# Filter part: the next image's load and its normalisation on the Pool engine moved earlier, into the previous image's channel sets

A Trainium2 kernel in raw Bass, reviewed for correctness before it was run.

## The reference

~~~python
import numpy as np
import jax
import jax.numpy as jnp
def _softmax(x, axis=-1):
    return jax.nn.softmax(x, axis=axis)
def _gelu(x):
    return jax.nn.gelu(x, approximate=True)
def _silu(x):
    return jax.nn.silu(x)
def _sigmoid(x):
    return jax.nn.sigmoid(x)
def _layernorm(x, axis=-1, eps=1e-05):
    m = jnp.mean(x, axis=axis, keepdims=True)
    v = jnp.var(x, axis=axis, keepdims=True)
    return (x - m) / jnp.sqrt(v + eps)
def _scatter_add(tgt, idx, src, axis=0):
    return tgt.at[idx].add(src)
def _segment_sum(src, seg, n):
    return jax.ops.segment_sum(src, seg, n)
kernel_name = 'mk_conv_preact_d2_conv_nchw64_r2_ae7098'
def setup_inputs(seed: int=0):
    np.random.seed(seed)
    _w = jnp.asarray
    def _rec_inputs():
        import jax
        import jax.numpy as jnp
        _gk = jax.random.key(seed)
        x = -0.0001329 + 0.9999 * jax.random.normal(jax.random.fold_in(_gk, 1), (32, 32, 96, 96), jnp.float32)
        return x
    x = _rec_inputs()
    def _L0_conv_setup():
        import jax, jax.numpy as jnp
        import numpy as np
        from jax import lax
        E, K = (6, 3)
        def _dwconv(x, w, b):
            y = lax.conv_general_dilated(x, w, window_strides=(1, 1), padding=[(1, 1), (1, 1)], dimension_numbers=('NCHW', 'OIHW', 'NCHW'), feature_group_count=w.shape[0])
            return y + b[None, :, None, None]
        def _gate(x, fc0_w, fc0_b, fc1_w, fc1_b):
            pooled = jnp.max(x, axis=(2, 3)) + jnp.mean(x, axis=(2, 3))
            g = jax.nn.leaky_relu(pooled @ fc1_w.T + fc1_b, 0.2)
            noise = jax.nn.softplus(pooled @ fc0_w.T + fc0_b)
            nz = (noise - noise.mean(axis=1, keepdims=True)) / jnp.std(noise, axis=1, ddof=1, keepdims=True)
            _, idx = lax.top_k(g + nz, K)
            b_rows = jnp.arange(g.shape[0])[:, None]
            mask = jnp.zeros_like(g).at[b_rows, idx].set(1.0)
            logits = jnp.where(mask > 0, g, -jnp.inf)
            return jax.nn.softmax(logits, axis=1)
        key = jax.random.key(seed)
        ks = jax.random.split(key, 9)
        B, C, H, W = (32, 32, 96, 96)
        return {'x': jax.random.normal(ks[0], (B, C, H, W), jnp.float32), 'fc0_w': jax.random.normal(ks[1], (E, C), jnp.float32) * 0.1, 'fc0_b': jax.random.normal(ks[2], (E,), jnp.float32) * 0.1, 'fc1_w': jax.random.normal(ks[3], (E, C), jnp.float32) * 0.1, 'fc1_b': jax.random.normal(ks[4], (E,), jnp.float32) * 0.1, 'w1': jax.random.normal(ks[5], (E, C, 1, 3, 3), jnp.float32) * 0.1, 'b1': jax.random.normal(ks[6], (E, C), jnp.float32) * 0.1, 'w2': jax.random.normal(ks[7], (E, C, 1, 3, 3), jnp.float32) * 0.1, 'b2': jax.random.normal(ks[8], (E, C), jnp.float32) * 0.1}
    _L0_conv_all = _L0_conv_setup()
    _L0_conv_in = {k: v for k, v in _L0_conv_all.items() if k in ('fc0_w', 'fc0_b', 'fc1_w', 'fc1_b', 'w1', 'b1', 'w2', 'b2')}
    del _L0_conv_all
    def _L1_conv_setup():
        import jax, jax.numpy as jnp
        import numpy as np
        P = 8
        def _forward(x, w_in, dw_k, fft_filter, w_out):
            b, c, H, W = x.shape
            x = jnp.einsum('oc,bchw->bohw', w_in, x)
            C2 = x.shape[1]
            xp = x.reshape(b, C2, H // P, P, W // P, P).transpose(0, 1, 2, 4, 3, 5)
            xf = jnp.fft.rfft2(xp.astype(jnp.float32)) * fft_filter
            xp = jnp.fft.irfft2(xf, s=(P, P))
            x = xp.transpose(0, 1, 2, 4, 3, 5).reshape(b, C2, H, W)
            y = jax.lax.conv_general_dilated(x, dw_k, window_strides=(1, 1), padding='SAME', dimension_numbers=('NCHW', 'OIHW', 'NCHW'), feature_group_count=C2)
            hid = C2 // 2
            x1, x2 = (y[:, :hid], y[:, hid:])
            g = jax.nn.gelu(x1, approximate=False) * x2
            return jnp.einsum('oc,bchw->bohw', w_out, g)
        key = jax.random.key(seed)
        k1, k2, k3, k4 = jax.random.split(key, 4)
        dim, hidden = (32, 85)
        h2 = hidden * 2
        x = jax.random.normal(k1, (4, dim, 128, 128), dtype=jnp.float32)
        w_in = jax.random.normal(k2, (h2, dim), dtype=jnp.float32) * 0.02
        dw_k = jax.random.normal(k3, (h2, 1, 3, 3), dtype=jnp.float32) * 0.02
        fft_filter = jnp.ones((h2, 1, 1, P, P // 2 + 1), dtype=jnp.float32)
        w_out = jax.random.normal(k4, (dim, hidden), dtype=jnp.float32) * 0.02
        return {'x': x, 'w_in': w_in, 'dw_k': dw_k, 'fft_filter': fft_filter, 'w_out': w_out}
    _L1_conv_all = _L1_conv_setup()
    _L1_conv_in = {k: v for k, v in _L1_conv_all.items() if k in ('w_in', 'dw_k', 'fft_filter', 'w_out')}
    del _L1_conv_all
    return {'x': x, 'L0_conv_fc0_w': _L0_conv_in['fc0_w'], 'L0_conv_fc0_b': _L0_conv_in['fc0_b'], 'L0_conv_fc1_w': _L0_conv_in['fc1_w'], 'L0_conv_fc1_b': _L0_conv_in['fc1_b'], 'L0_conv_w1': _L0_conv_in['w1'], 'L0_conv_b1': _L0_conv_in['b1'], 'L0_conv_w2': _L0_conv_in['w2'], 'L0_conv_b2': _L0_conv_in['b2'], 'L1_conv_w_in': _L1_conv_in['w_in'], 'L1_conv_dw_k': _L1_conv_in['dw_k'], 'L1_conv_fft_filter': _L1_conv_in['fft_filter'], 'L1_conv_w_out': _L1_conv_in['w_out']}
def reference(x, L0_conv_fc0_w, L0_conv_fc0_b, L0_conv_fc1_w, L0_conv_fc1_b, L0_conv_w1, L0_conv_b1, L0_conv_w2, L0_conv_b2, L1_conv_w_in, L1_conv_dw_k, L1_conv_fft_filter, L1_conv_w_out):
    import jax
    import jax.numpy as jnp
    def _L0_conv_ref(x, fc0_w, fc0_b, fc1_w, fc1_b, w1, b1, w2, b2):
        import jax, jax.numpy as jnp
        import numpy as np
        from jax import lax
        E, K = (6, 3)
        def _dwconv(x, w, b):
            y = lax.conv_general_dilated(x, w, window_strides=(1, 1), padding=[(1, 1), (1, 1)], dimension_numbers=('NCHW', 'OIHW', 'NCHW'), feature_group_count=w.shape[0])
            return y + b[None, :, None, None]
        def _gate(x, fc0_w, fc0_b, fc1_w, fc1_b):
            pooled = jnp.max(x, axis=(2, 3)) + jnp.mean(x, axis=(2, 3))
            g = jax.nn.leaky_relu(pooled @ fc1_w.T + fc1_b, 0.2)
            noise = jax.nn.softplus(pooled @ fc0_w.T + fc0_b)
            nz = (noise - noise.mean(axis=1, keepdims=True)) / jnp.std(noise, axis=1, ddof=1, keepdims=True)
            _, idx = lax.top_k(g + nz, K)
            b_rows = jnp.arange(g.shape[0])[:, None]
            mask = jnp.zeros_like(g).at[b_rows, idx].set(1.0)
            logits = jnp.where(mask > 0, g, -jnp.inf)
            return jax.nn.softmax(logits, axis=1)
        cof = _gate(x, fc0_w, fc0_b, fc1_w, fc1_b)
        out = jnp.zeros_like(x)
        for e in range(E):
            h = _dwconv(x, w1[e], b1[e])
            h = jax.nn.relu(h)
            h = _dwconv(h, w2[e], b2[e])
            out = out + cof[:, e][:, None, None, None] * h
        return out
    def _L1_conv_ref(x, w_in, dw_k, fft_filter, w_out):
        import jax, jax.numpy as jnp
        import numpy as np
        P = 8
        def _forward(x, w_in, dw_k, fft_filter, w_out):
            b, c, H, W = x.shape
            x = jnp.einsum('oc,bchw->bohw', w_in, x)
            C2 = x.shape[1]
            xp = x.reshape(b, C2, H // P, P, W // P, P).transpose(0, 1, 2, 4, 3, 5)
            xf = jnp.fft.rfft2(xp.astype(jnp.float32)) * fft_filter
            xp = jnp.fft.irfft2(xf, s=(P, P))
            x = xp.transpose(0, 1, 2, 4, 3, 5).reshape(b, C2, H, W)
            y = jax.lax.conv_general_dilated(x, dw_k, window_strides=(1, 1), padding='SAME', dimension_numbers=('NCHW', 'OIHW', 'NCHW'), feature_group_count=C2)
            hid = C2 // 2
            x1, x2 = (y[:, :hid], y[:, hid:])
            g = jax.nn.gelu(x1, approximate=False) * x2
            return jnp.einsum('oc,bchw->bohw', w_out, g)
        return _forward(x, w_in, dw_k, fft_filter, w_out)
    def _gn(v, G=32, eps=1e-05):
        B_, C_, H_, W_ = v.shape
        g = v.reshape(B_, G, C_ // G, H_, W_)
        m = jnp.mean(g, axis=(2, 3, 4), keepdims=True)
        s = jnp.var(g, axis=(2, 3, 4), keepdims=True)
        return ((g - m) / jnp.sqrt(s + eps)).reshape(v.shape)
    def _ln_c(v, eps=1e-06):
        m = jnp.mean(v, axis=1, keepdims=True)
        s = jnp.var(v, axis=1, keepdims=True)
        return (v - m) / jnp.sqrt(s + eps)
    def _ln_t(v, eps=1e-05):
        m = jnp.mean(v, axis=-1, keepdims=True)
        s = jnp.var(v, axis=-1, keepdims=True)
        return (v - m) / jnp.sqrt(s + eps)
    def _to_tokens(v):
        B_, C_, H_, W_ = v.shape
        return v.reshape(B_, C_, H_ * W_).transpose(0, 2, 1)
    def _from_tokens(t, like):
        B_, C_, H_, W_ = like.shape
        return t.transpose(0, 2, 1).reshape(B_, C_, H_, W_)
    x = x + _L0_conv_ref(_gn(x), L0_conv_fc0_w, L0_conv_fc0_b, L0_conv_fc1_w, L0_conv_fc1_b, L0_conv_w1, L0_conv_b1, L0_conv_w2, L0_conv_b2)
    x = x + _L1_conv_ref(_gn(x), L1_conv_w_in, L1_conv_dw_k, L1_conv_fft_filter, L1_conv_w_out)
    return x
_drawn_inputs = setup_inputs
def setup_inputs(seed=0):
    import zlib
    import numpy as np
    out = dict(_drawn_inputs(seed))
    spreads = {'L1_conv_fft_filter': (1.0, 0.6)}
    factors = {'L0_conv_fc0_w': 4.745,
     'L0_conv_fc1_b': 8.0,
     'L0_conv_b1': 4.307,
     'L1_conv_w_in': 8.0,
     'L1_conv_dw_k': 8.0,
     'L1_conv_w_out': 8.0}
    for name, (base, spread) in spreads.items():
        noise = np.random.default_rng([zlib.crc32(name.encode()), seed]).standard_normal(out[name].shape)
        drawn = base * np.exp(spread * noise) if base else spread * noise
        out[name] = jnp.asarray(drawn.astype(out[name].dtype))
    for name, factor in factors.items():
        out[name] = (out[name] * factor).astype(out[name].dtype)
    return out
~~~

## The kernel before

This version passed the check below.

Parts that the change does not touch are left out, as marked.

~~~python
from contextlib import ExitStack
import numpy as np
import concourse.bass as bass
from concourse import mybir
F32 = mybir.dt.float32
I32 = mybir.dt.int32
ALU = mybir.AluOpType
ACT = mybir.ActivationFunctionType
AX = mybir.AxisListType
P = 128
B, C, H, W = 32, 32, 96, 96
E, K = 6, 3
IMG = P // C
G = B // IMG
PX = H * W
WP = W + 2
TAPS = [(dy, dx) for dy in range(3) for dx in range(3)]
NT = len(TAPS)
GN_EPS = 1e-5
NBLK = 3
RO = H // NBLK
RH = RO + 2
RI = RO + 4
Q = 4
J = C // Q
GB = 2
NGRP = B // GB
NSET = B * J
GJ = GB * J
KX = 3 * RI
# ... lines 31 to 33 left out
XF = C * NBLK * WP
NXIN = 2
JH = J // 2
# ... lines 37 to 58 left out
def constant_rows():
# ... lines 60 to 73 left out
    return np.tile(v.reshape(12, 1, NBLK * WP), (1, C, 1)).reshape(12, XF).astype(np.float32)
# ... lines 75 to 80 left out
GATE = ["msum", "mean", "d", "dsum", "dd", "dv", "vsum", "veps", "mx",
# ... lines 82 to 87 left out
NG = len(GATE)
NORM = ["msum", "mean", "d", "dd", "dv", "vsum", "veps", "rstd", "nmr"]
NN = len(NORM)
def experts_part(nc, x, fc0_w, fc0_b, fc1_w, fc1_b, w1, b1, w2, b2, x1, norm2):
# ... lines 92 to 98 left out
    tri_c = inl(np.tile(np.tril(np.ones((E, E)), -1).reshape(1, E, E), (GB, 1, 1)), "lower_first")
    slot_c = inl(np.tile(np.arange(E).reshape(1, E), (GB, 1)), "numbers")
    tab2 = nc.dram_tensor("conv2_tables", [E * RH, T2W], F32, kind="Internal")
# ... lines 102 to 104 left out
    with ExitStack() as ctx:
        def sb(name, shape, dt=F32):
            return ctx.enter_context(nc.sbuf_tensor(name, shape, dt))
        def sem(name):
            return ctx.enter_context(nc.semaphore(name))
# ... lines 110 to 152 left out
        ps1 = ctx.enter_context(nc.psum_tensor("ps1", [P, 4, 512], F32))
        ps2 = ctx.enter_context(nc.psum_tensor("ps2", [P, 2, 512], F32))
        pgA = ctx.enter_context(nc.psum_tensor("pgA", [P, 512], F32))
        pgB = ctx.enter_context(nc.psum_tensor("pgB", [P, 512], F32))
# ... lines 157 to 159 left out
        NUN = NU1 + NU2
# ... lines 161 to 193 left out
        PEG = ["moments", "logits", "rows", "scale", "bias"]
        pe_at = lambda g, name: g * len(PEG) + PEG.index(name) + 1
        NCONST = 4 + E
        NGC = 6 + GB * (2 * Q + 2)
# ... lines 198 to 307 left out
        def _(pool):
            MS = nc.gpsimd.memset
# ... lines 310 to 358 left out
        def _(act):
            A = nc.scalar.activation
# ... lines 361 to 368 left out
            def relu(T, h):
                p, n = 2 * T + h, T // J
                if T % J == 0 and h == 0:
                    act.wait_ge(s_gd, gate_at(n // GB, "sc"))
                if h == 0 and T >= 3:
                    act.wait_ge(s_c2, T - 2)
                act.wait_ge(s_c1, p + 1)
# ... lines 376 to 401 left out
            for T in range(NSET):
                g, u = T // GJ, T % GJ
                if T + 1 < NSET:
                    relu(T + 1, 0)
                    relu(T + 1, 1)
                if g + 1 < NGRP and u == 7:
                    gate_noise(g + 1)
                if g + 1 < NGRP and u == 9:
                    gate_softmax(g + 1)
        @block.tensor
        def _(pe):
            MM = nc.tensor.matmul
# ... lines 414 to 507 left out
            for T in range(NSET):
# ... lines 509 to 511 left out
                if g + 1 < NGRP:
# ... lines 513 to 519 left out
                    if u == 11:
                        biases(g + 1)
                if g > 0 and u == 3:
                    norm_moments(g - 1)
                conv2(T)
            norm_moments(NGRP - 1)
        @block.vector
        def _(dve):
            TS, TT, STT = nc.vector.tensor_scalar, nc.vector.tensor_tensor, nc.vector.scalar_tensor_tensor
            RED, TC = nc.vector.tensor_reduce, nc.vector.tensor_copy
            by_row = lambda t: t.rearrange("p (f r) -> p f r", f=Q)
            spread_q = lambda t: t.unsqueeze(2).broadcast_to([GJ, Q, RO])
            def x_stats(n, a, e):
                dve.wait_ge(s_xr[n % 4], (n // 4 + 1) * 16 * Q)
                if n >= GB and a == 0 and n % GB == 0:
                    dve.wait_ge(s_gp, pe_at(n // GB - 1, "moments"))
                o = n % GB * J
# ... lines 537 to 654 left out
            def x1_aggr(T):
                g = T // GJ
                dve.wait_ge(s_b1, T + 1)
                if g >= 2 and T % GJ == 0:
                    dve.wait_ge(s_np, g - 1)
                nc.vector.bn_aggr(sm1[g % 2][:, T % GJ, :], bn1[:, T % 2, :]).then_inc(s_a1, 1)
# ... lines 661 to 677 left out
            for T in range(NSET):
# ... lines 679 to 705 left out
                if T >= 2:
                    x1_aggr(T - 2)
                if g > 0 and u == 3:
                    norm_moments(g - 1)
                if g > 0 and u == 4:
                    norm_rows(g - 1)
            x1_bn(NSET - 1)
# ... lines 713 to 716 left out
HID = 85
H2 = 2 * HID
T8 = 8
SR = T8
NS = H // SR
NPAIR = W // (2 * T8)
SPX = SR * W
NF = T8 // 2 + 1
NPR = W // T8
NPC = (H // T8) * NPR
NQUAD = 4
NPQ = NPC // NQUAD
PXQ = PX // NQUAD
NV = T8 * T8
NT4 = 44
NCH = 2 * NT4
NCOL = 2 * NCH
NTAPC = NV + 4 * T8 + 4
NPAIRC = NTAPC // 2
SETS = [3, 3, 3, 3, 3, 3, 2, 2]
NSETS = len(SETS)
CUT = [sum(SETS[:s]) for s in range(NSETS + 1)]
SLOTS = max(SETS)
PADR = NPR + 1
PATCHPAD = PADR * PADR
RUN = 4 * SLOTS * PATCHPAD
EDGE = PADR + 1
WSTEP = 4
NW = NPQ // WSTEP
SIDE_SHIFT = [-PADR, PADR, -1, 1]
CORNER_SHIFT = [-PADR - 1, PADR - 1, -PADR + 1, PADR + 1]
def channels_at(h, odd):
    out_half = h ^ odd
    first = NT4 * out_half + odd
    return first, len(range(first, min(NT4 * out_half + NT4, HID), 2))
def cas_table():
    m = np.arange(T8)
    turn = (m[:, None, None, None] * m[None, None, :, None] + m[None, :, None, None] * m[None, None, None, :]) % T8
    a = 2 * np.pi * turn / T8
    return (np.cos(a) + np.sin(a)).reshape(T8, T8, T8 * T8)
def tap_columns():
    cas = cas_table()
    a = np.zeros((NT, NTAPC, T8 * T8))
    def put(q, tap, r, c):
        if 0 <= r < T8 and 0 <= c < T8:
            a[tap, q] = cas[:, :, r * T8 + c].reshape(-1) / (T8 * T8)
    for k, (dy, dx) in enumerate(TAPS):
        for r in range(T8):
            for c in range(T8):
                put(r * T8 + c, k, r + dy - 1, c + dx - 1)
        for m in range(T8):
            q = NV + m
            if dy == 0:
                put(q, k, T8 - 1, m + dx - 1)
            if dy == 2:
                put(q + T8, k, 0, m + dx - 1)
            if dx == 0:
                put(q + 2 * T8, k, m + dy - 1, T8 - 1)
            if dx == 2:
                put(q + 3 * T8, k, m + dy - 1, 0)
        q = NV + 4 * T8
        if (dy, dx) == (0, 0):
            put(q, k, T8 - 1, T8 - 1)
        if (dy, dx) == (2, 0):
            put(q + 1, k, 0, T8 - 1)
        if (dy, dx) == (0, 2):
            put(q + 2, k, T8 - 1, 0)
        if (dy, dx) == (2, 2):
            put(q + 3, k, 0, 0)
    return a.reshape(NT, NTAPC * T8 * T8).astype(np.float32)
def cas_twice():
    c = cas_table().reshape(T8 * T8, T8 * T8).T
    return np.tile(c, (2, 2)).astype(np.float32)
def filter_spread():
    s = np.zeros((T8, NF, T8, T8))
    for u in range(T8):
        for v in range(T8):
            m = (-u) % T8
            if v in (0, T8 // 2):
                s[u, v, u, v] += 0.5
                s[m, v, u, v] += 0.5
            elif v < NF:
                s[u, v, u, v] = 1
            else:
                s[m, T8 - v, u, v] = 1
    return np.tile(s.reshape(T8 * NF, T8 * T8), (1, 2)).astype(np.float32)
def border_select():
    s = np.zeros((T8, T8, T8, T8))
    for m in range(T8):
        s[m, 0, 0, m] = 1
        s[m, 1, T8 - 1, m] = 1
        s[m, 2, m, 0] = 1
        s[m, 3, m, T8 - 1] = 1
    for j, (r, c) in enumerate(((0, 0), (T8 - 1, 0), (0, T8 - 1), (T8 - 1, T8 - 1))):
        s[j, 4, r, c] = 1
    return np.tile(s.reshape(NV, NV), (2, 1)).astype(np.float32)
def filter_part(nc, x1, norm2, w_in, dw_k, filt, w_out, out):
    inl = lambda a, name: nc.inline_tensor(np.ascontiguousarray(a, dtype=np.float32), name=name)
    taps_c = inl(tap_columns(), "tap_columns")
    cas_c = inl(cas_twice(), "hartley")
    spread_c = inl(filter_spread(), "filter_spread")
    select_c = inl(border_select(), "border_select")
    eye_c = inl(np.tile(np.eye(NV), (2, 1)), "eye2")
    x1v = x1.ap().rearrange("g (b c) (q t) -> (g b) q c t", b=IMG, q=NQUAD)
    n2v = norm2.ap().rearrange("g (b c) t -> c (g b) t", b=IMG)
    ov = out.rearrange("n c (q h) w -> n q c (h w)", q=NQUAD)
    with ExitStack() as ctx:
        def sb(name, shape):
            return ctx.enter_context(nc.sbuf_tensor(name, shape, F32))
        def sem(name):
            return ctx.enter_context(nc.semaphore(name))
        tbl = sb("channel_tables", [P, NCH, 2 * NV])
        U = sb("hidden_patches", [P, NCH, NPC])
        gt = sb("gated", [P, NT4, NPC])
        be = [sb(f"border{i}", [P, RUN + 2 * EDGE]) for i in range(2)]
        bd = [sb(f"neighbours{i}", [P, RUN]) for i in range(2)]
        ct = [sb(f"channels_first{i}", [P, 2 * 512]) for i in range(2)]
        gl = [sb(f"gelu{i}", [P, SLOTS * NPC]) for i in range(2)]
        xr = [sb(f"x1_image{i}", [P, PXQ]) for i in range(2)]
        xn = sb("x1_normed", [P, PXQ])
        ident = sb("ident2", [P, NV])
        sel = sb("select", [P, NV])
        wi = sb("w_in_t", [P, NCOL])
        wo = sb("w_out_t", [P, 2, C])
        nrm = sb("norm_scale_bias", [P, B, 2])
        ps = ctx.enter_context(nc.psum_tensor("ps", [P, 8, 512], F32))
        NA = NPAIRC - 1
        ta = [gt[0:NT].rearrange("p a b -> p (a b)")[:, 0:NA * P], gl[0][0:NT, 0:P]]
        mid = U.rearrange("p a b -> p (a b)")[:, 0:NPAIRC * NCOL].rearrange("p (j c) -> p j c", c=NCOL)
        cas_s, fh, w_nat = xn[:, 0:P], xn[:, P:P + NCOL], xn[:, 512:512 + H2]
        k_nat, kT = xn[0:NT, 768:768 + H2], xn[0:NT, 1024:1024 + NCOL]
        fT, spr = xn[0:T8 * NF, 1280:1280 + H2], xn[0:T8 * NF, 1536:1536 + P]
        s_c = sem("tables_loaded")
        s_nw = sem("norm_loaded")
        s_ow = sem("w_out_loaded")
        s_z = sem("zeroed")
        s_k = sem("weights_sorted")
        s_f = sem("filter_spread")
        s_fe = sem("filter_copied")
        s_a = sem("taps_done")
        s_ae = sem("taps_filtered")
        s_x = sem("pixels_done")
        s_xe = [sem(f"pixels_copied{i}") for i in range(2)]
        s_xr = [sem(f"x1_loaded{i}") for i in range(2)]
        s_os = [sem(f"out_stored{i}") for i in range(2)]
        s_xn = sem("x1_normed")
        s_w = sem("w_in_done")
        s_we = [sem(f"w_in_copied{i}") for i in range(2)]
        s_p = sem("border_done")
        s_pe = [sem(f"border_copied{i}") for i in range(2)]
        s_b = [sem(f"neighbours_moved{i}") for i in range(2)]
        s_bc = [sem(f"corners_moved{i}") for i in range(2)]
        s_h = sem("hidden_own_done")
        s_y = sem("hidden_done")
        s_g = sem("gelu_done")
        s_m = sem("gated_done")
        s_t = sem("transposed")
        s_te = [sem(f"transposed_copied{i}") for i in range(2)]
        s_wo = sem("w_out_done")
        s_r = sem("residual_added")
        block = ctx.enter_context(nc.Block())
        NMOVE = 4
        NG = NPAIRC // 2
        GX = ([(slice(2 * j, 2 * (j + min(5, 32 - j)) - 1, 2), j, min(5, 32 - j)) for j in range(0, 32, 5)]
              + [(slice(NV + a, NV + a + 49, 16), 32 + 4 * a, 4) for a in range(4)] + [(slice(NV + 4, NV + 21, 16), 48, 2)])
        NGX = len(GX)
        def need(eng, s, value):
            if value > 0:
                eng.wait_ge(s, value)
        def half(h):
            return slice(NV * h, NV * h + NV)
        def table_columns(e, h):
            cols, _j, _n = GX[e]
            step = h if cols.step == 2 else 8 * h
            return tbl[:, :, cols.start + step:cols.stop + step:cols.step].rearrange("p c q -> p q c")
        def sorted_channels(copy, to, frm):
            for h in range(2):
                for odd in range(2):
                    first, n = channels_at(h, odd)
                    o = to[:, NCH * h:NCH * h + NCH].rearrange("p (y t) -> p y t", y=2)[:, :, odd:odd + 2 * n - 1:2]
                    last = copy(o, frm.rearrange("p (y t) -> p y t", y=2)[:, :, first:first + 2 * n - 1:2])
            return last
        def patches_of(v):
            return v // 3, 4 * (v % 3)
        @block.sync
        def _(sp):
            cdma = lambda o, i: sp.dma_start(o, i).then_inc(s_c, 16)
            def load(n):
                b = n % 2
                need(sp, s_os[b], n // 2 * 16 * NQUAD)
                for q in range(NQUAD):
                    sp.dma_start(xr[b][C * q:C * q + C, :], x1v[n, q]).then_inc(s_xr[b], 16)
            def store(n):
                b = n % 2
                sp.wait_ge(s_r, (n + 1) * NW)
                for q in range(NQUAD):
                    sp.dma_start(ov[n, q], xr[b][C * q:C * q + C, :]).then_inc(s_os[b], 16)
            def move(S):
                b = S % 2
                sp.wait_ge(s_pe[0], S + 1)
                sp.wait_ge(s_pe[1], S + 1)
                need(sp, s_y, 2 * (S - 1))
                for a in range(4):
                    f = EDGE + SIDE_SHIFT[a]
                    sp.dma_start(bd[b][a:P:8, :], be[b][a:P:8, f:f + RUN]).then_inc(s_b[b], 16)
            with nc.allow_non_contiguous_dma(reason="small weight tables, once"):
                cdma(fT, filt.rearrange("o a b u v -> (a b u v) o"))
                cdma(spr, spread_c.ap())
                cdma(k_nat, dw_k.rearrange("o a u v -> (a u v) o"))
                cdma(ta[0], taps_c.ap()[:, 0:NA * P])
                cdma(ta[1], taps_c.ap()[:, NA * P:NPAIRC * P])
                cdma(cas_s, cas_c.ap())
                for q in range(NQUAD):
                    cdma(w_nat[C * q:C * q + C, :], w_in.rearrange("o c -> c o"))
                load(0)
                for q in range(NQUAD):
                    sp.dma_start(nrm[C * q:C * q + C, :, :], n2v).then_inc(s_nw, 16)
                sp.wait_ge(s_z, 1)
                for odd in range(2):
                    for x in range(2):
                        out_half = x ^ odd
                        g = NT4 * out_half
                        n = min(NT4, HID - g)
                        sp.dma_start(wo[NV * x:NV * x + n, odd, :], w_out.rearrange("c o -> o c")[g:g + n, :]).then_inc(s_ow, 16)
            sp.dma_start(sel[:, :], select_c.ap()).then_inc(s_ow, 16)
            sp.dma_start(ident[:, :], eye_c.ap()).then_inc(s_ow, 16)
            load(1)
            for k in range(B):
                for s in range(NSETS):
                    move(NSETS * k + s)
                    if s == 1 and k > 0:
                        store(k - 1)
                    if s == 4 and k > 0 and k + 1 < B:
                        load(k + 1)
            store(B - 1)
            for b in range(2):
                sp.wait_ge(s_os[b], B // 2 * 16 * NQUAD)
        @block.gpsimd
        def _(pool):
            MS = nc.gpsimd.memset
            MS(kT, 0.0)
            MS(wi[:, :], 0.0)
            MS(ct[0][:, :], 0.0)
            MS(ct[1][:, :], 0.0)
            MS(wo[:, :, :], 0.0).then_inc(s_z, 1)
            pool.wait_ge(s_z, 1)
            pool.wait_ge(s_c, 16 * 10)
            sorted_channels(nc.gpsimd.tensor_copy, kT, k_nat)
            sorted_channels(nc.gpsimd.tensor_copy, wi, w_nat).then_inc(s_k, 1)
            for i in range(2):
                MS(be[i][:, :], 0.0)
                MS(bd[i][:, :], 0.0)
            MS(tbl[:, :, NV:2 * NV], 0.0).then_inc(s_z, 1)
            pool.wait_ge(s_nw, 16 * NQUAD)
            pool.wait_ge(s_x, 2 * NGX)
            def move_corners(S):
                b = S % 2
                pool.wait_ge(s_pe[0], S + 1)
                pool.wait_ge(s_pe[1], S + 1)
                need(pool, s_y, 2 * (S - 1))
                for j in range(4):
                    f, r = EDGE + CORNER_SHIFT[j], 8 * j + 4
                    pool.dma_start(bd[b][r:P:NV, :], be[b][r:P:NV, f:f + RUN]).then_inc(s_bc[b], 16)
            for k in range(B):
                pool.wait_ge(s_xr[k % 2], (k // 2 + 1) * 16 * NQUAD)
                need(pool, s_w, 2 * NW * k)
                o = xn.rearrange("p (k c r w) -> p k c r w", k=3, r=T8, c=NPR)
                i = xr[k % 2].rearrange("p (k r c w) -> p k c r w", k=3, r=T8, c=NPR)
                for r in range(3):
                    last = nc.gpsimd.tensor_scalar(o[:, r], i[:, r], nrm[:, k, 0:1], nrm[:, k, 1:2], ALU.mult, ALU.add)
                last.then_inc(s_xn, 1)
                for s in range(NSETS):
                    move_corners(NSETS * k + s)
        def w_in_copy(eng, copy, pair, k, v):
            eng.wait_ge(s_w, 2 * (NW * k + v) + pair + 1)
            o = U.rearrange("p c (q n) -> p q n c", q=NQUAD)[:, 2 * pair:2 * pair + 2, WSTEP * v:WSTEP * v + WSTEP, :]
            i = ps[:, 4 + 2 * pair:6 + 2 * pair, 0:WSTEP * NCH].rearrange("p q (n c) -> p q n c", c=NCH)
            copy(o, i).then_inc(s_we[pair], 1)
        def border_copy(eng, copy, part, S):
            b, n = S % 2, SETS[S % NSETS]
            eng.wait_ge(s_p, S + 1)
            need(eng, s_b[b], S // 2 * NMOVE * 16)
            need(eng, s_bc[b], S // 2 * NMOVE * 16)
            for i in (2 * part, 2 * part + 1):
                o = be[b][:, EDGE:EDGE + RUN].rearrange("p (i u r c) -> p i u r c", i=4, u=SLOTS, r=PADR)
                last = copy(o[:, i, 0:n, 0:NPR, 0:NPR], ps[:, 4 + i, 0:n * NPC].rearrange("p (u r c) -> p u r c", u=n, r=NPR))
            last.then_inc(s_pe[part], 1)
        def transposed_copy(eng, copy, x, k, v):
            j, r = NW * k + v, slice(NV * x, NV * x + NT4)
            eng.wait_ge(s_t, j + 1)
            need(eng, s_wo, j - 1)
            copy(ct[j % 2][r, :], ps[r, 0:2, :].rearrange("p a b -> p (a b)")).then_inc(s_te[x], 1)
        @block.scalar
        def _(act):
            A = nc.scalar.activation
            act.wait_ge(s_z, 2)
            for e in range(NGX):
                act.wait_ge(s_x, 2 * e + 1)
                n = GX[e][2]
                nc.scalar.copy(table_columns(e, 0), ps[:, 2 * (e % 2), 0:n * NCH].rearrange("p (q c) -> p q c", c=NCH)).then_inc(s_xe[0], 1)
            def gelu(S, odd):
                n = SETS[S % NSETS] * NPC
                act.wait_ge(s_y, 2 * S + odd + 1)
                need(act, s_m, 2 * S + odd - 1)
                A(gl[odd][:, 0:n], ps[:, 2 * odd, 0:n], ACT.Gelu).then_inc(s_g, 1)
            for k in range(B + 1):
                for v in range(NW):
                    if k < B:
                        w_in_copy(act, nc.scalar.copy, 0, k, v)
                    if k > 0:
                        transposed_copy(act, nc.scalar.copy, 0, k - 1, v)
                if k < B:
                    border_copy(act, nc.scalar.copy, 0, NSETS * k)
                    border_copy(act, nc.scalar.copy, 0, NSETS * k + 1)
                    for s in range(NSETS):
                        if s + 2 < NSETS:
                            border_copy(act, nc.scalar.copy, 0, NSETS * k + s + 2)
                        gelu(NSETS * k + s, 0)
                        gelu(NSETS * k + s, 1)
        @block.tensor
        def _(pe):
            MM = nc.tensor.matmul
            pe.wait_ge(s_c, 16 * 10)
            MM(ps[:, 0, 0:H2], spr, fT, start=True, stop=True).then_inc(s_f, 1)
            pe.wait_ge(s_k, 1)
            for g in range(NG):
                need(pe, s_ae, g - 3)
                for j in range(2 * g, 2 * g + 2):
                    h, r = divmod(j, NA)
                    o = (j - 2 * g) * NCOL
                    last = MM(ps[:, 4 + g % 4, o:o + NCOL], ta[h][:, r * P:(r + 1) * P], kT, start=True, stop=True)
                last.then_inc(s_a, 1)
            pe.wait_ge(s_ae, NG)
            for e in range(NGX):
                _cols, j, n = GX[e]
                for h in range(2):
                    need(pe, s_xe[h], e - 1)
                    for g in range(2):
                        last = MM(ps[half(g), 2 * (e % 2) + h, 0:n * NCH], cas_s[half(h), half(g)],
                                  mid[half(h), j:j + n, NCH * g:NCH * g + NCH], start=True, stop=True)
                    last.then_inc(s_x, 1)
            def w_in_step(k, v, pair):
                if v == 0 and pair == 0:
                    pe.wait_ge(s_xn, k + 1)
                need(pe, s_we[pair], NW * k + v)
                if k == 0 and v == 0:
                    pe.wait_ge(s_xe[pair], NGX)
                for i in range(WSTEP):
                    for q in (2 * pair, 2 * pair + 1):
                        cq = slice(C * q, C * q + C)
                        for h in range(2):
                            last = MM(ps[half(h), 4 + q, i * NCH:(i + 1) * NCH], xn[cq, (WSTEP * v + i) * NV:(WSTEP * v + i + 1) * NV], wi[cq, NCH * h:NCH * h + NCH],
                                      start=True, stop=True)
                last.then_inc(s_w, 1)
            def border(S):
                k, s = divmod(S, NSETS)
                need(pe, s_pe[0], S)
                need(pe, s_pe[1], S)
                if s == 0:
                    pe.wait_ge(s_we[0], NW * (k + 1))
                    pe.wait_ge(s_we[1], NW * (k + 1))
                for odd in range(2):
                    for m in range(CUT[s], CUT[s + 1]):
                        o = (m - CUT[s]) * NPC
                        for y in range(2):
                            i, j = 2 * odd + y, NT4 * y + 2 * m + odd
                            for h in range(2):
                                last = MM(ps[half(h ^ y), 4 + i, o:o + NPC], tbl[half(h), j, NV:2 * NV], U[half(h), j, :],
                                          start=True, stop=True)
                last.then_inc(s_p, 1)
            def hidden(S):
                k, s = divmod(S, NSETS)
                need(pe, s_m, 2 * S)
                if s == 0:
                    need(pe, s_r, NW * k)
                for m in range(CUT[s], CUT[s + 1]):
                    o = (m - CUT[s]) * NPC
                    for y in range(2):
                        for odd in range(2):
                            i, j = 2 * odd + y, NT4 * y + 2 * m + odd
                            for h in range(2):
                                first = m == CUT[s]
                                last = MM(ps[half(h ^ odd), i, o:o + NPC], tbl[half(h), j, 0:NV], U[half(h), j, :],
                                          start=first, stop=True, skip_group_check=not first)
                last.then_inc(s_h, 1)
            def add_neighbours(S):
                b, n = S % 2, SETS[S % NSETS]
                pe.wait_ge(s_h, S + 1)
                pe.wait_ge(s_b[b], (S // 2 + 1) * NMOVE * 16)
                pe.wait_ge(s_bc[b], (S // 2 + 1) * NMOVE * 16)
                v = bd[b].rearrange("p (i u r c) -> p i u r c", i=4, u=SLOTS, r=PADR)
                for odd in range(2):
                    for y in range(2):
                        i = 2 * odd + y
                        for h in range(2):
                            last = MM(ps[half(h ^ odd), i, 0:n * NPC], sel[half(h ^ y), :], v[half(h ^ y), i, 0:n, 0:NPR, 0:NPR],
                                      start=False, stop=True, skip_group_check=True)
                    last.then_inc(s_y, 1)
            def transposes(k, v):
                j = NW * k + v
                if v == 0:
                    pe.wait_ge(s_m, 2 * NSETS * (k + 1))
                need(pe, s_te[0], j)
                need(pe, s_te[1], j)
                for q in range(NQUAD):
                    for i in range(2):
                        for odd in range(2):
                            n = NPQ * q + WSTEP * v + 2 * i + odd
                            o = P * q + NV * i
                            for x in range(2):
                                r = half(x ^ odd)
                                last = MM(ps[NV * x:NV * x + NT4, odd, o:o + NV], gt[r, :, n], ident[r, :], start=True, stop=True)
                last.then_inc(s_t, 1)
            def w_out_step(k, v):
                j = NW * k + v
                pe.wait_ge(s_te[0], j + 1)
                pe.wait_ge(s_te[1], j + 1)
                need(pe, s_r, j - 1)
                for odd in range(2):
                    for q in range(NQUAD):
                        o = ps[C * q:C * q + C, 2 + j % 2, 0:WSTEP * NV].rearrange("p (i s n) -> p s i n", i=2, s=2)[:, odd]
                        last = MM(o, wo[:, odd, :], ct[j % 2][:, 512 * odd + P * q:512 * odd + P * q + P], start=True, stop=True)
                last.then_inc(s_wo, 1)
            pe.wait_ge(s_ow, 16 * 6)
            for k in range(B + 1):
                for v in range(NW):
                    if k < B:
                        w_in_step(k, v, 0)
                        w_in_step(k, v, 1)
                    if k > 0:
                        transposes(k - 1, v)
                        if v > 0:
                            w_out_step(k - 1, v - 1)
                if k > 0:
                    w_out_step(k - 1, NW - 1)
                if k < B:
                    border(NSETS * k)
                    border(NSETS * k + 1)
                    for s in range(NSETS):
                        if s + 2 < NSETS:
                            border(NSETS * k + s + 2)
                        hidden(NSETS * k + s)
                        add_neighbours(NSETS * k + s)
        @block.vector
        def _(dve):
            TT, TC = nc.vector.tensor_tensor, nc.vector.tensor_copy
            nc.vector.memset(fh, 0.0).then_inc(s_fe, 1)
            dve.wait_ge(s_fe, 1)
            dve.wait_ge(s_f, 1)
            sorted_channels(TC, fh, ps[:, 0, 0:H2]).then_inc(s_fe, 1)
            dve.wait_ge(s_fe, 2)
            for g in range(NG):
                dve.wait_ge(s_a, g + 1)
                TT(mid[:, 2 * g:2 * g + 2, :], ps[:, 4 + g % 4, 0:2 * NCOL].rearrange("p (j c) -> p j c", c=NCOL),
                   fh.unsqueeze(1).broadcast_to([P, 2, NCOL]), ALU.mult).then_inc(s_ae, 1)
            dve.wait_ge(s_z, 2)
            for e in range(NGX):
                dve.wait_ge(s_x, 2 * e + 2)
                n = GX[e][2]
                TC(table_columns(e, 1), ps[:, 2 * (e % 2) + 1, 0:n * NCH].rearrange("p (q c) -> p q c", c=NCH)).then_inc(s_xe[1], 1)
            def gate(S, odd):
                k, s = divmod(S, NSETS)
                n = SETS[s]
                dve.wait_ge(s_g, 2 * S + odd + 1)
                if s == 0:
                    need(dve, s_t, NW * k)
                o = gt.rearrange("p (t s) n -> p t s n", s=2)[:, CUT[s]:CUT[s + 1], odd, :]
                TT(o, gl[odd][:, 0:n * NPC].rearrange("p (t m) -> p t m", m=NPC),
                   ps[:, 2 * odd + 1, 0:n * NPC].rearrange("p (t m) -> p t m", m=NPC), ALU.mult).then_inc(s_m, 1)
            def residual(k, v):
                j = NW * k + v
                if v == 0:
                    dve.wait_ge(s_xr[k % 2], (k // 2 + 1) * 16 * NQUAD)
                dve.wait_ge(s_wo, j + 1)
                r, c = patches_of(v)
                t = xr[k % 2].rearrange("p (k r c w) -> p k r c w", k=3, r=T8, c=NPR)[:, r, :, c:c + WSTEP, :]
                TT(t, ps[:, 2 + j % 2, 0:WSTEP * NV].rearrange("p (c r w) -> p r c w", c=WSTEP, r=T8), t, ALU.add).then_inc(s_r, 1)
            for k in range(B + 1):
# ... lines 1195 to 1211 left out
_INS = ["x", "L0_conv_fc0_w", "L0_conv_fc0_b", "L0_conv_fc1_w", "L0_conv_fc1_b", "L0_conv_w1", "L0_conv_b1",
        "L0_conv_w2", "L0_conv_b2", "L1_conv_w_in", "L1_conv_dw_k", "L1_conv_fft_filter", "L1_conv_w_out"]
def build(nc, x, fc0_w, fc0_b, fc1_w, fc1_b, w1, b1, w2, b2, w_in, dw_k, filt, w_out, out):
    x1 = nc.dram_tensor("x1", [G, P, PX], F32, kind="Internal")
    norm2 = nc.dram_tensor("norm2", [G, P, 2], F32, kind="Internal")
    experts_part(nc, x, fc0_w, fc0_b, fc1_w, fc1_b, w1, b1, w2, b2, x1, norm2)
    filter_part(nc, x1, norm2, w_in, dw_k, filt, w_out, out)
def kernel(**inputs):
# ... lines 1220 to 1225 left out
    for name in _INS:
        a = _np.ascontiguousarray(inputs[name])
        arrays[f"in_{name}_dram"] = a
        args.append(nc.dram_tensor(f"in_{name}_dram", a.shape, _mybir.dt.from_np(a.dtype), kind="ExternalInput").ap())
    out = nc.dram_tensor("out_0_dram", (B, C, H, W), F32, kind="ExternalOutput").ap()
# ... lines 1231 to 1234 left out
~~~

## The change

The change takes the normalisation of each x1 image off the critical path at the start of that image. The body becomes `normalise(k)`, which runs once before the loop and then for image k + 1 after the sixth corner move of image k. TensorE then finds `xn` ready when it reaches the next `w_in_step`. The load of image k + 1 is issued one set earlier so that its data arrive in time, and the destination view of `xn` is rewritten along with the move.

~~~diff
--- before.py
+++ after.py
@@ -945,9 +945,9 @@
                 for s in range(NSETS):
                     move(NSETS * k + s)
                     if s == 1 and k > 0:
                         store(k - 1)
-                    if s == 4 and k > 0 and k + 1 < B:
+                    if s == 3 and k > 0 and k + 1 < B:
                         load(k + 1)
             store(B - 1)
             for b in range(2):
                 sp.wait_ge(s_os[b], B // 2 * 16 * NQUAD)
@@ -976,18 +976,22 @@
                 need(pool, s_y, 2 * (S - 1))
                 for j in range(4):
                     f, r = EDGE + CORNER_SHIFT[j], 8 * j + 4
                     pool.dma_start(bd[b][r:P:NV, :], be[b][r:P:NV, f:f + RUN]).then_inc(s_bc[b], 16)
-            for k in range(B):
+            def normalise(k):
                 pool.wait_ge(s_xr[k % 2], (k // 2 + 1) * 16 * NQUAD)
                 need(pool, s_w, 2 * NW * k)
-                o = xn.rearrange("p (k c r w) -> p k c r w", k=3, r=T8, c=NPR)
+                o = xn.rearrange("p (k r c w) -> p k c r w", k=3, r=T8, c=NPR)
                 i = xr[k % 2].rearrange("p (k r c w) -> p k c r w", k=3, r=T8, c=NPR)
                 for r in range(3):
                     last = nc.gpsimd.tensor_scalar(o[:, r], i[:, r], nrm[:, k, 0:1], nrm[:, k, 1:2], ALU.mult, ALU.add)
                 last.then_inc(s_xn, 1)
+            normalise(0)
+            for k in range(B):
                 for s in range(NSETS):
                     move_corners(NSETS * k + s)
+                    if s == 5 and k + 1 < B:
+                        normalise(k + 1)
         def w_in_copy(eng, copy, pair, k, v):
             eng.wait_ge(s_w, 2 * (NW * k + v) + pair + 1)
             o = U.rearrange("p c (q n) -> p q n c", q=NQUAD)[:, 2 * pair:2 * pair + 2, WSTEP * v:WSTEP * v + WSTEP, :]
             i = ps[:, 4 + 2 * pair:6 + 2 * pair, 0:WSTEP * NCH].rearrange("p q (n c) -> p q n c", c=NCH)
~~~

## The check

The check is the build for the chip, then a run in the instruction-level simulator with its race detector on. The run must end, and the outputs must be finite and agree with the reference within bounds. The ways it can end:

A. it passes
B. a data race: two accesses to the same memory (SBUF, PSUM or DRAM) that nothing orders, a PSUM bank conflict among them
C. a semaphore race: a wait that different increments can meet, or an increment or clear that is not ordered with a wait and can change what the wait sees
D. deadlock or hang: instructions wait on each other for ever, whether the build finds the cycle, the simulator stops, or the run times out
E. NaN or inf turns up in an output or on the way
F. wrong values: finite, but they differ from the reference by more than the check allows
G. a read of memory that was never written or still holds another tile's data, or an access out of bounds
H. the build refuses the kernel: no space, an operand or instruction that the hardware rules do not allow, or a check of the builder such as low-precision accumulation
I. the chip stops the program with an error

## The review, before the run

**Ordering on `xn`.** Pool writes it and the `w_in_step` matmuls read it.
- `normalise(k + 1)` waits with `need(pool, s_w, 2 * NW * k)` on its own argument, so for 2·9·(k+1). Each image adds 18 to `s_w`, so every matmul reading image k is done first.
- PE waits for `s_xn` ≥ k + 1 before image k. There are 32 increments and 32 waits, and an early increment is harmless.
- The setup views inside `xn` (`cas_s`, `fh`) are still protected by `pool.wait_ge(s_x, 2 * NGX)` before `normalise(0)`.

**Ordering on `xr`.**
- `load(k + 1)` at s == 3 still follows `store(k - 1)` at s == 1 on the same queue. It waits `s_os[b]` for (k+1)//2·64, which is every store from that buffer so far.
- `store` waits for `s_r`, so the residual's writes to the buffer are finished. Pool's older read of it is ordered through `s_xn`, the matmuls and the residual.
- `normalise(k + 1)` waits `s_xr[(k+1) % 2]` for ((k+1)//2+1)·64, exactly the count after that load. Image 1 uses the initial `load(1)`. Image 31 is loaded and normalised during k = 30.

**Deadlock.**
- Pool's corner moves 8k+6 and 8k+7 now sit behind the wait for image k + 1.
- That load needs `move(8k+3)` issued and `store(k - 1)` complete. The store needs the residual of k − 1, which PE and DVE finish before `border(8k)`.
- None of these needs a corner move beyond 8k+5, so there is no cycle. SP stalling on `s_os` at s == 3 only delays `move(8k+4)`.

**Engine rules.** The operation is elementwise within each partition. The Trainium skill's "GPSIMD Engine Reference" says each core serves its own 16 partitions, so no core reads what another wrote. `xn`, `xr` and `nrm` are all in SBUF. No PSUM bank use changes.

**Layout of `xn`.** This place deserves the least trust. The destination is now `xn.rearrange("p (k r c w) -> p k r c w", k=3, r=T8, c=NPR)`, the same string as the source view of `xr`. Both `o[:, r]` and `i[:, r]` have shape [128, 8, 12, 8] with strides 96, 8, 1. The three instructions therefore scale and shift each element in place order, and `xn` keeps the image's row-major order.

`xr` is certainly row-major. `store` sends it straight to `n c (q h) w`, and `residual` indexes it as (k r c w) while turning its PSUM patches from `(c r w)` to `r c w`.

The consumer has not changed. `w_in_step` takes `xn[cq, (WSTEP * v + i) * NV:(WSTEP * v + i + 1) * NV]`, 64 contiguous values, as the pixels of one 8×8 patch. That needs the free axis grouped as (k c r w), which is how the removed line grouped it.

With numbers: slice 0 should hold rows 0–7 of columns 0–7, at source offsets 0–7, 96–103, 192–199 and so on. It now holds offsets 0–63, which is row 0, columns 0–63. Slice 1 holds row 0 columns 64–95 followed by row 1 columns 0–31.

The Hartley tables, `border_select`, the neighbour moves and `patches_of` all still treat U's partition as r·8+c within a patch and its last index as the patch number. The filter and the depthwise convolution thus act on scrambled pixels, and the results are added back at true patch positions.

Nothing downstream undoes this. Shapes agree and every element is written and finite, so neither the build nor the race detector objects.

**Size of the error.** After the input factors, `w_in` has spread 0.16 over 32 channels, the depthwise taps 0.16 over nine, and `w_out` 0.16 over 85. The branch is then roughly 0.3 in standard deviation beside x1 near 1. Using the wrong pixels gives an error of the same order over nearly the whole image, far beyond rounding.

Chances: A 7%, B 3%, C 1%, D 2%, E 0.5%, F 84%, G 1%, H 1%, I 0.5%.

Forecast: F.

## The result

The version gave wrong values.

~~~text
output 0 (32, 32, 96, 96): relative error 4.478e-01 (under 2e-2 is asked for); farthest at (24, 12, 32, 35): -4.340928077697754 for -0.34137773513793945
~~~

## The repair

A later version passed the same check. Against the failing version:

~~~diff
--- before.py
+++ after.py
@@ -852,36 +852,37 @@
         s_z = sem("zeroed")
         s_k = sem("weights_sorted")
         s_f = sem("filter_spread")
         s_fe = sem("filter_copied")
         s_a = sem("taps_done")
         s_ae = sem("taps_filtered")
         s_x = sem("pixels_done")
         s_xe = [sem(f"pixels_copied{i}") for i in range(2)]
         s_xr = [sem(f"x1_loaded{i}") for i in range(2)]
-        s_os = [sem(f"out_stored{i}") for i in range(2)]
+        s_os = [[sem(f"out_stored{i}{r}") for r in range(3)] for i in range(2)]
         s_xn = sem("x1_normed")
         s_w = sem("w_in_done")
         s_we = [sem(f"w_in_copied{i}") for i in range(2)]
         s_p = sem("border_done")
         s_pe = [sem(f"border_copied{i}") for i in range(2)]
         s_b = [sem(f"neighbours_moved{i}") for i in range(2)]
         s_bc = [sem(f"corners_moved{i}") for i in range(2)]
         s_h = sem("hidden_own_done")
         s_y = sem("hidden_done")
         s_g = sem("gelu_done")
         s_m = sem("gated_done")
         s_t = sem("transposed")
         s_te = [sem(f"transposed_copied{i}") for i in range(2)]
         s_wo = sem("w_out_done")
         s_r = sem("residual_added")
         block = ctx.enter_context(nc.Block())
         NMOVE = 4
+        THIRD = PXQ // 3
         NG = NPAIRC // 2
         GX = ([(slice(2 * j, 2 * (j + min(5, 32 - j)) - 1, 2), j, min(5, 32 - j)) for j in range(0, 32, 5)]
               + [(slice(NV + a, NV + a + 49, 16), 32 + 4 * a, 4) for a in range(4)] + [(slice(NV + 4, NV + 21, 16), 48, 2)])
         NGX = len(GX)
         def need(eng, s, value):
             if value > 0:
                 eng.wait_ge(s, value)
         def half(h):
             return slice(NV * h, NV * h + NV)
@@ -895,108 +896,106 @@
                     first, n = channels_at(h, odd)
                     o = to[:, NCH * h:NCH * h + NCH].rearrange("p (y t) -> p y t", y=2)[:, :, odd:odd + 2 * n - 1:2]
                     last = copy(o, frm.rearrange("p (y t) -> p y t", y=2)[:, :, first:first + 2 * n - 1:2])
             return last
         def patches_of(v):
             return v // 3, 4 * (v % 3)
         @block.sync
         def _(sp):
             cdma = lambda o, i: sp.dma_start(o, i).then_inc(s_c, 16)
-            def load(n):
+            def load(n, r):
                 b = n % 2
-                need(sp, s_os[b], n // 2 * 16 * NQUAD)
+                need(sp, s_os[b][r], n // 2 * 16 * NQUAD)
                 for q in range(NQUAD):
-                    sp.dma_start(xr[b][C * q:C * q + C, :], x1v[n, q]).then_inc(s_xr[b], 16)
-            def store(n):
+                    sp.dma_start(xr[b][C * q:C * q + C, THIRD * r:THIRD * (r + 1)],
+                                 x1v[n, q, :, THIRD * r:THIRD * (r + 1)]).then_inc(s_xr[b], 16)
+            def store(n, r):
                 b = n % 2
-                sp.wait_ge(s_r, (n + 1) * NW)
+                sp.wait_ge(s_r, n * NW + 3 * r + 3)
                 for q in range(NQUAD):
-                    sp.dma_start(ov[n, q], xr[b][C * q:C * q + C, :]).then_inc(s_os[b], 16)
+                    sp.dma_start(ov[n, q, :, THIRD * r:THIRD * (r + 1)],
+                                 xr[b][C * q:C * q + C, THIRD * r:THIRD * (r + 1)]).then_inc(s_os[b][r], 16)
             def move(S):
                 b = S % 2
                 sp.wait_ge(s_pe[0], S + 1)
                 sp.wait_ge(s_pe[1], S + 1)
                 need(sp, s_y, 2 * (S - 1))
                 for a in range(4):
                     f = EDGE + SIDE_SHIFT[a]
                     sp.dma_start(bd[b][a:P:8, :], be[b][a:P:8, f:f + RUN]).then_inc(s_b[b], 16)
             with nc.allow_non_contiguous_dma(reason="small weight tables, once"):
                 cdma(fT, filt.rearrange("o a b u v -> (a b u v) o"))
                 cdma(spr, spread_c.ap())
                 cdma(k_nat, dw_k.rearrange("o a u v -> (a u v) o"))
                 cdma(ta[0], taps_c.ap()[:, 0:NA * P])
                 cdma(ta[1], taps_c.ap()[:, NA * P:NPAIRC * P])
                 cdma(cas_s, cas_c.ap())
                 for q in range(NQUAD):
                     cdma(w_nat[C * q:C * q + C, :], w_in.rearrange("o c -> c o"))
-                load(0)
+                for r in range(3):
+                    load(0, r)
                 for q in range(NQUAD):
                     sp.dma_start(nrm[C * q:C * q + C, :, :], n2v).then_inc(s_nw, 16)
                 sp.wait_ge(s_z, 1)
                 for odd in range(2):
                     for x in range(2):
                         out_half = x ^ odd
                         g = NT4 * out_half
                         n = min(NT4, HID - g)
                         sp.dma_start(wo[NV * x:NV * x + n, odd, :], w_out.rearrange("c o -> o c")[g:g + n, :]).then_inc(s_ow, 16)
             sp.dma_start(sel[:, :], select_c.ap()).then_inc(s_ow, 16)
             sp.dma_start(ident[:, :], eye_c.ap()).then_inc(s_ow, 16)
-            load(1)
+            for r in range(3):
+                load(1, r)
             for k in range(B):
+                if k > 0:
+                    store(k - 1, 0)
+                    store(k - 1, 1)
+                    if k + 1 < B:
+                        load(k + 1, 0)
+                        load(k + 1, 1)
                 for s in range(NSETS):
                     move(NSETS * k + s)
                     if s == 1 and k > 0:
-                        store(k - 1)
+                        store(k - 1, 2)
                     if s == 3 and k > 0 and k + 1 < B:
-                        load(k + 1)
-            store(B - 1)
+                        load(k + 1, 2)
+            for r in range(3):
+                store(B - 1, r)
             for b in range(2):
-                sp.wait_ge(s_os[b], B // 2 * 16 * NQUAD)
+                for r in range(3):
+                    sp.wait_ge(s_os[b][r], B // 2 * 16 * NQUAD)
         @block.gpsimd
         def _(pool):
             MS = nc.gpsimd.memset
             MS(kT, 0.0)
             MS(wi[:, :], 0.0)
             MS(ct[0][:, :], 0.0)
             MS(ct[1][:, :], 0.0)
             MS(wo[:, :, :], 0.0).then_inc(s_z, 1)
             pool.wait_ge(s_z, 1)
             pool.wait_ge(s_c, 16 * 10)
             sorted_channels(nc.gpsimd.tensor_copy, kT, k_nat)
             sorted_channels(nc.gpsimd.tensor_copy, wi, w_nat).then_inc(s_k, 1)
             for i in range(2):
                 MS(be[i][:, :], 0.0)
                 MS(bd[i][:, :], 0.0)
             MS(tbl[:, :, NV:2 * NV], 0.0).then_inc(s_z, 1)
             pool.wait_ge(s_nw, 16 * NQUAD)
             pool.wait_ge(s_x, 2 * NGX)
-            def move_corners(S):
-                b = S % 2
-                pool.wait_ge(s_pe[0], S + 1)
-                pool.wait_ge(s_pe[1], S + 1)
-                need(pool, s_y, 2 * (S - 1))
-                for j in range(4):
-                    f, r = EDGE + CORNER_SHIFT[j], 8 * j + 4
-                    pool.dma_start(bd[b][r:P:NV, :], be[b][r:P:NV, f:f + RUN]).then_inc(s_bc[b], 16)
-            def normalise(k):
-                pool.wait_ge(s_xr[k % 2], (k // 2 + 1) * 16 * NQUAD)
+            for k in range(B):
+                pool.wait_ge(s_xr[k % 2], 3 * (k // 2 + 1) * 16 * NQUAD)
                 need(pool, s_w, 2 * NW * k)
-                o = xn.rearrange("p (k r c w) -> p k c r w", k=3, r=T8, c=NPR)
+                o = xn.rearrange("p (k c r w) -> p k c r w", k=3, r=T8, c=NPR)
                 i = xr[k % 2].rearrange("p (k r c w) -> p k c r w", k=3, r=T8, c=NPR)
                 for r in range(3):
                     last = nc.gpsimd.tensor_scalar(o[:, r], i[:, r], nrm[:, k, 0:1], nrm[:, k, 1:2], ALU.mult, ALU.add)
                 last.then_inc(s_xn, 1)
-            normalise(0)
-            for k in range(B):
-                for s in range(NSETS):
-                    move_corners(NSETS * k + s)
-                    if s == 5 and k + 1 < B:
-                        normalise(k + 1)
         def w_in_copy(eng, copy, pair, k, v):
             eng.wait_ge(s_w, 2 * (NW * k + v) + pair + 1)
             o = U.rearrange("p c (q n) -> p q n c", q=NQUAD)[:, 2 * pair:2 * pair + 2, WSTEP * v:WSTEP * v + WSTEP, :]
             i = ps[:, 4 + 2 * pair:6 + 2 * pair, 0:WSTEP * NCH].rearrange("p q (n c) -> p q n c", c=NCH)
             copy(o, i).then_inc(s_we[pair], 1)
         def border_copy(eng, copy, part, S):
             b, n = S % 2, SETS[S % NSETS]
             eng.wait_ge(s_p, S + 1)
             need(eng, s_b[b], S // 2 * NMOVE * 16)
@@ -1017,32 +1016,44 @@
             for e in range(NGX):
                 act.wait_ge(s_x, 2 * e + 1)
                 n = GX[e][2]
                 nc.scalar.copy(table_columns(e, 0), ps[:, 2 * (e % 2), 0:n * NCH].rearrange("p (q c) -> p q c", c=NCH)).then_inc(s_xe[0], 1)
             def gelu(S, odd):
                 n = SETS[S % NSETS] * NPC
                 act.wait_ge(s_y, 2 * S + odd + 1)
                 need(act, s_m, 2 * S + odd - 1)
                 A(gl[odd][:, 0:n], ps[:, 2 * odd, 0:n], ACT.Gelu).then_inc(s_g, 1)
+            def move_corners(S):
+                b = S % 2
+                act.wait_ge(s_pe[0], S + 1)
+                act.wait_ge(s_pe[1], S + 1)
+                need(act, s_y, 2 * (S - 1))
+                for j in range(4):
+                    f, r = EDGE + CORNER_SHIFT[j], 8 * j + 4
+                    act.dma_start(bd[b][r:P:NV, :], be[b][r:P:NV, f:f + RUN]).then_inc(s_bc[b], 16)
             for k in range(B + 1):
                 for v in range(NW):
                     if k < B:
                         w_in_copy(act, nc.scalar.copy, 0, k, v)
                     if k > 0:
                         transposed_copy(act, nc.scalar.copy, 0, k - 1, v)
                 if k < B:
                     border_copy(act, nc.scalar.copy, 0, NSETS * k)
                     border_copy(act, nc.scalar.copy, 0, NSETS * k + 1)
+                    move_corners(NSETS * k)
+                    move_corners(NSETS * k + 1)
                     for s in range(NSETS):
                         if s + 2 < NSETS:
                             border_copy(act, nc.scalar.copy, 0, NSETS * k + s + 2)
                         gelu(NSETS * k + s, 0)
                         gelu(NSETS * k + s, 1)
+                        if s + 2 < NSETS:
+                            move_corners(NSETS * k + s + 2)
         @block.tensor
         def _(pe):
             MM = nc.tensor.matmul
             pe.wait_ge(s_c, 16 * 10)
             MM(ps[:, 0, 0:H2], spr, fT, start=True, stop=True).then_inc(s_f, 1)
             pe.wait_ge(s_k, 1)
             for g in range(NG):
                 need(pe, s_ae, g - 3)
                 for j in range(2 * g, 2 * g + 2):
@@ -1184,19 +1195,19 @@
                 dve.wait_ge(s_g, 2 * S + odd + 1)
                 if s == 0:
                     need(dve, s_t, NW * k)
                 o = gt.rearrange("p (t s) n -> p t s n", s=2)[:, CUT[s]:CUT[s + 1], odd, :]
                 TT(o, gl[odd][:, 0:n * NPC].rearrange("p (t m) -> p t m", m=NPC),
                    ps[:, 2 * odd + 1, 0:n * NPC].rearrange("p (t m) -> p t m", m=NPC), ALU.mult).then_inc(s_m, 1)
             def residual(k, v):
                 j = NW * k + v
                 if v == 0:
-                    dve.wait_ge(s_xr[k % 2], (k // 2 + 1) * 16 * NQUAD)
+                    dve.wait_ge(s_xr[k % 2], 3 * (k // 2 + 1) * 16 * NQUAD)
                 dve.wait_ge(s_wo, j + 1)
                 r, c = patches_of(v)
                 t = xr[k % 2].rearrange("p (k r c w) -> p k r c w", k=3, r=T8, c=NPR)[:, r, :, c:c + WSTEP, :]
                 TT(t, ps[:, 2 + j % 2, 0:WSTEP * NV].rearrange("p (c r w) -> p r c w", c=WSTEP, r=T8), t, ALU.add).then_inc(s_r, 1)
             for k in range(B + 1):
                 for v in range(NW):
                     if k < B:
                         w_in_copy(dve, TC, 1, k, v)
                     if k > 0:
~~~

## Which parts matter

Each of these was run through the same check:

- only the part of the repair at lines 972 to 993 (from `def move_corners(S):`) of the failing version: deadlocked ("DeadlockException: Deadlock detected! / simulate(): machine quiescent with 32 timeline(s) still parked — deadlock: /   core 0 I-18168: parked on SemWait { wait: SyncWait { sync_type: semaphore, id: 161, ant_name: Some("border_copied0"), wait_mode: sem_ge_imm, wait_value: Some(1), wait_reg: None }, receive_overhead_ns: 0 }")
- only the part of the repair at lines 1026 to 1035 (from `for k in range(B + 1):`) of the failing version: failed with a data race ("RaceCondition: Single-core race (core 0) / WRITE(neighbours0) without proper synchronization with prior op WRITE(neighbours0) that updates corners_moved0 to 16, but this WRITE only waited on corners_moved0 >= 0. Both are SDMA packets (numbered per (queue, engine) ring, over the whole run, in the order their producers registered them): prior is packets on SWDGE queue 0 (qPoolDynamic) engines 0,1 (#0 on engine 0); current is packets on HWDGE queue of Activation (qActDynamicHW) engines 0,1 (#26 on engine 0): different DMA queues, and nothing but a waited se")
- the repair without its part at lines 972 to 993 (from `def move_corners(S):`) of the failing version: failed with a data race ("RaceCondition: Single-core race (core 0) / WRITE(neighbours0) without proper synchronization with prior op WRITE(neighbours0) that updates corners_moved0 to 16, but this WRITE only waited on corners_moved0 >= 0. Both are SDMA packets (numbered per (queue, engine) ring, over the whole run, in the order their producers registered them): prior is packets on SWDGE queue 0 (qPoolDynamic) engines 0,1 (#0 on engine 0); current is packets on HWDGE queue of Activation (qActDynamicHW) engines 0,1 (#26 on engine 0): different DMA queues, and nothing but a waited se")
- the repair without its part at lines 1040 to 1193 (from `@block.tensor`) of the failing version: deadlocked ("DeadlockException: Deadlock detected! / simulate(): machine quiescent with 43 timeline(s) still parked — deadlock: /   core 0 I-18211: parked on SemWait { wait: SyncWait { sync_type: semaphore, id: 165, ant_name: Some("border_copied0"), wait_mode: sem_ge_imm, wait_value: Some(5), wait_reg: None }, receive_overhead_ns: 0 }")

## Why

**The fault.** `normalise` builds its destination view with the wrong axis order:

`o = xn.rearrange("p (k r c w) -> p k c r w", k=3, r=T8, c=NPR)`

The version that passed wrote `"p (k c r w) -> p k c r w"`. In the changed line the group in brackets says how `xn` lies in memory, and it now says row-major, the same as the source view of `xr`.

The three `tensor_scalar` instructions therefore scale and shift each element without moving it. `xn` becomes a normalised copy of the row-major image instead of a patch-major one.

**The arithmetic.** Each third of a partition's `xn` has 8 rows × 96 columns = 768 values. The pixel at row r, patch c, column w belongs at 64c + 8r + w. The changed line puts it at 96r + 8c + w.

The two agree only when 11r = 7c, that is for (r, c) = (0, 0) and (7, 11). So 16 of the 768 values stay in place.

The reader did not change. `w_in_step` takes `xn[cq, (WSTEP * v + i) * NV:(WSTEP * v + i + 1) * NV]` as one 8×8 patch. Slice 0 now holds columns 0–63 of row 0.

The filter and border tables in `tbl`, `border_select` and `residual` still treat the 64 positions as 8r + w of one patch. The filter and convolution thus work on scrambled pixels, and their results are added to `xr` at the true patch positions. Every value is written and finite, so the tool reports only a relative error of 4.478e-01 against a bound of 2e-2.

**What repairs it.** The line `o = xn.rearrange("p (k c r w) -> p k c r w", k=3, r=T8, c=NPR)` in the repair restores the patch-major view. That is a cure, because the matmuls again receive the pixels that the tables expect.

The rest of the repair concerns scheduling:
- loads and stores are cut into thirds, with `s_os` split to match;
- the `s_xr` waits are tripled, because three loads per image now increment it;
- the corner moves go from Pool to Activation;
- the body of `normalise` goes back inline into Pool's loop over the images. That loop no longer moves corners, so image k + 1 can still be normalised as soon as the `s_xr` and `s_w` waits allow.

By the wait counts, early normalisation was ordered correctly in the failing version. The repair also keeps the changed condition `s == 3` for the last third of the load.

**What the partial runs show.** None of the four got as far as comparing values.
- The part at lines 972 to 993 alone contains the layout cure. It also makes Pool wait for 192 on `s_xr[0]`, while the undivided `load(0)` gives 64. Without `xn`, TensorE never starts image 0, which fits a waiter on `border_copied0` ≥ 1. That part also leaves no engine moving corners.
- The Activation part alone, and the repair without 972 to 993, have corner moves on both Pool and Activation. Both write `neighbours0`, and that is the reported race.
- The repair without 1040 to 1193 deadlocks. The diff places the insertion of `move_corners(NSETS * k + s + 2)` just before `@block.tensor`, so it appears to belong to this part. Set 2's corners then never move, `border_copy` for set 4 waits for 128 on `s_bc[0]`, and `border_copied0` stops at 4. That fits the waiter at 5.

**Not settled.** No run changes the layout line alone. The smallest repair is that one line in the failing version, with everything else kept: not run. It rests on the index arithmetic and on the passing version before the change. The exact size of the error is not derived here.

## On a chip

The fault would give the same kind of wrong output on a chip: the access patterns themselves put the pixels in the wrong places, whatever the timing, and the changed lines are not seen to break a hardware rule that would raise an error. This rests on the code; no run on a chip is shown.

## The review in hindsight

The review forecast F, and the run agrees. The deciding step was to compare the rewritten view with a reader that the diff leaves alone: "The consumer has not changed." It then worked out one slice, "It now holds offsets 0–63, which is row 0, columns 0–63", against the offsets 0–7, 96–103, 192–199 that a patch needs. That turns an edit of two letters in a string into a certain permutation.

It also closed the scheduling suspicions with counts, 2·9·(k+1) on `s_w` and 64 per load on `s_xr`. The failing run reported neither a race nor a deadlock, which fits.

The size estimate, a branch of roughly 0.3 beside x1 near 1, was rough. The measured relative error was 0.448, the same order and more than twenty times the bound, so the estimate supported the letter. Two details need correcting, and neither touches the conclusion. After the rearrange to `p k c r w`, both `o[:, r]` and `i[:, r]` have shape [128, 12, 8, 8] with strides 8, 96, 1, not [128, 8, 12, 8] with strides 96, 8, 1; the two views still match. The printed waits tie the residual of k − 1 to `hidden(8k)`, through `need(pe, s_r, NW * k)`, rather than to `border(8k)`; the absence of a cycle does not depend on this.

## What to carry to other kernels

When code is moved into a helper, compare every rearrange string in it, letter by letter, with the line it replaces. A bracketed group states the memory order, and swapping two names there keeps the shape while permuting the data. Take one slice that the unchanged reader uses and write out which source offsets now land in it. In this run a row-major copy in place of a patch-major one was caught only by the comparison with the reference.
